# A change to a kernel

A Trainium2 kernel in raw Bass. Each change is traced through the code before it is run; then its result is given, and at the end why.

## The inputs

From the reference program:

~~~python
kernel_name = 'mk_conv_preact_d2_conv_nchw16_35c695'
~~~

The reference program's inputs, by name, type and shape:

~~~text
x: float32 [8, 16, 512, 512]
L0_conv_w_fft_real: float32 [16, 16, 3, 3, 3]
L0_conv_w_fft_imag: float32 [16, 16, 3, 3, 3]
L0_conv_rot_w: float32 [3, 16]
L0_conv_rot_b: float32 [3]
L0_conv_bn_gamma: float32 [3]
L0_conv_bn_beta: float32 [3]
L1_conv_weight: float32 [16, 16, 3, 3]
~~~

## The kernel

This version passes the check below. Parts that the changes do not touch are left out, as marked.

~~~python
from contextlib import ExitStack
import concourse.bass as bass
from concourse import mybir
F32 = mybir.dt.float32
F16 = mybir.dt.float16
BF16 = mybir.dt.bfloat16
ALU = mybir.AluOpType
ACT = mybir.ActivationFunctionType
AX = mybir.AxisListType
B, C, H, W = 8, 16, 512, 512
P = 128
NPIX = H * W
GROUP = 2
K3 = 27
PITCH = W // 2 + 1
TROWS = H // 4 + 1
FOUT = TROWS * PITCH
FIN = (TROWS + 1) * PITCH + 1
BANK = 512
CB = 2
CH = CB * BANK
NFULL = FOUT // CH
NCH = NFULL + 1
TAIL = FOUT - NFULL * CH
TWIN = FIN - NFULL * CH
ROWS_CH = 4
NS = 6
RING = NS * CH
NP = 3
STEPS = 2 * NCH
THIRD = NCH // NP
AHEAD = 6
LAG = 5
HEAD = 5
SUM_LAG = 7
PRIMED = 8
LEAD = 8
GN_EPS, BN_EPS = 1e-5, 1e-5
YS = 16.0
WS = 64.0
QS = 1.0 / (2 * YS) ** 2
PXP = NPIX // P
ACHUNK = 2048
NACH = PXP * C // ACHUNK
ASLOTS = 8
AROUND = 4
ABLK = ACHUNK // P
AS = 2.0 ** -8
_COLS = [("mask_g", 128), ("fold", 16), ("gm", 128), ("rep", 128), ("pair", 16), ("id16", 16),
         ("ones", 128), ("id0", 256), ("id1", 256), ("pmask", 2), ("row0", 1), ("rown", 1),
         ("u", 9), ("v", 9), ("cm", 4), ("sm", 3)]
COL = {}
# ... lines 53 to 56 left out
NCONST = _at
def conv_program(nc, x_pix, x_tiles, wf, rotw, small, w1band, consts, out):
    ctx = ExitStack()
    with ctx:
        def sb(name, shape, dt=F32):
            return ctx.enter_context(nc.sbuf_tensor(name, shape, dt))
        def sem(name):
            return ctx.enter_context(nc.semaphore(name))
        img = sb("img", [P, LEAD + FIN + 1])
        nat = sb("nat", [P, 2, RING + 2], F16)
        shf = sb("shf", [P, NS, 2, CH + 2], F16)
        wc = sb("wc", [P, 2, 2, 2, 2, 64], F16)
        cst = sb("cst", [P, NCONST])
        w32 = sb("w32", [P, 256])
        w132 = sb("w132", [P, 256])
        wtmp = sb("wtmp", [P, 256])
        stats = sb("stats", [P, (CB * NFULL + 1) * 6])
        gnp = sb("gnp", [P, 4, B])
        cur = sb("cur", [P, 2, 4])
        sm = sb("sm", [P, 32])
        smallp = sb("smallp", [P, 9])
        rw = sb("rw", [C, 3])
        wfs = sb("wfs", [2 * K3, 256])
        zc = sb("zc", [P, 320])
        zt = sb("zt", [2 * K3, 9 * B])
        zu = sb("zu", [2 * K3, 9 * B])
        tapsb = sb("tapsb", [9 * B, 256])
        zero = sb("zero", [P, 16], F16)
        zerof = sb("zerof", [P, PITCH])
        eps = sb("eps", [P, 1])
        ps = ctx.enter_context(nc.psum_tensor("ps", [P, 8, 512], F32))
        ahi = nat.rearrange("p f n -> p (f n)")[:, 0:AROUND * ABLK * (P + 2)].rearrange(
            "p (s k c) -> p s k c", s=AROUND, k=ABLK)
        alo = shf.rearrange("p q f n -> p (q f n)")[:, 0:AROUND * ACHUNK].bitcast(BF16).rearrange(
            "p (s k c) -> p s k c", s=AROUND, k=ABLK)
        taps = nc.dram_tensor("taps_scratch", [B, C, 5, 5, C], F32).ap()
        o = LEAD + AHEAD * CH
        apix = img[:, o:o + ASLOTS * ACHUNK].rearrange("p (s n) -> p s n", s=ASLOTS)
        o += ASLOTS * ACHUNK
        gmask = img[:, o:o + B * P].rearrange("p (b q) -> p b q", b=B)
        o += B * P
# ... lines 98 to 106 left out
        def c(name, parts=P):
            a, z = COL[name]
            return cst[0:parts, a:z]
# ... lines 110 to 123 left out
        x_in = [sem(f"x_in{s}") for s in range(NS)]
        w_in = sem("w_in")
        cur_ready = sem("cur_ready")
        y_act = sem("y_act")
        img_wrapped = sem("img_wrapped")
        sums_done = sem("sums_done")
        upper_done = sem("upper_done")
        y_ready = sem("y_ready")
        hi_ready = sem("hi_ready")
        lo_ready = sem("lo_ready")
        shf_in = [sem(f"shf_in{s}") for s in range(NS)]
        w_ready = sem("w_ready")
        pe_done = sem("pe_done")
        evac_done = sem("evac_done")
        st_in = sem("st_in")
        st_pe = sem("st_pe")
        st_var = sem("st_var")
        st_std = sem("st_std")
        out_done = [sem(f"out_done{s}") for s in range(NP)]
        y_raw = sem("y_raw")
        lo_part = sem("lo_part")
# ... lines 145 to 147 left out
        passed = sem("passed")
        def hold(eng, signal, value):
            eng.wait_ge(signal, value)
            eng.sem_inc(passed, 1)
        block = ctx.enter_context(nc.Block())
        def taps_out(eng, b, signal):
            for row in range(3):
                eng.dma_start(taps[b, :, 1 + row, 1:4, :].rearrange("c q o -> q c o"),
                              tapsb[9 * b + 3 * row:9 * b + 3 * row + 3, :].rearrange("q (c o) -> q c o", c=C)
                              ).then_inc(signal, 16)
        def step(b, layer, i, r):
            return b * STEPS + layer * NCH + i * NS + r
        def ring(layer, r):
            return (layer * NCH + r) % NS
        def rounds(b, layer, i, r):
            return b * (STEPS // NS) + i + (layer * NCH + r) // NS
        def shf_count(b, layer, i, r):
            s = ring(layer, r)
            both, lower = [(n + (s == NS - 1)) * 16 for n in (2, 1)]
            used0, used1 = len(range(s, NCH, NS)), len(range((s - NCH) % NS, NCH, NS))
            first = lower if s < HEAD else both
            layer0 = first + both * (used0 - 1)
            before = b * (layer0 + lower * used1)
            k = i + r // NS
            return before + (first + both * k if layer == 0 else layer0 + lower * (k + 1))
        def upper_count(b, layer, i, r):
            return b * (HEAD + NCH) + layer * HEAD + i * NS + r + 1
        def x_count(b, i, r):
            return 16 * (b * (6 if r % NS < 3 else 5) + i + r // NS + 1)
        def by_act(r):
            return r % 3 == 2
        def width_of(n):
            return TAIL if n == NFULL else CH
        def image_after(b):
            return nc.s_assert_within(b + 1, 1, B - 1, skip_runtime_bounds_check_because="b < B - 1 here")
        def image_before(b):
            return nc.s_assert_within(b - 1, 0, B - 1, skip_runtime_bounds_check_because="b > 0 here")
        @block.sync
        def _(sp):
            for dst, src in ((cst[:, :], consts), (rw[:, :], rotw), (smallp[:, :], small),
                             (wfs[:, :], wf), (w132[:, :], w1band)):
                sp.dma_start(dst, src).then_inc(const_in, 16)
            with sp.Fori(0, B) as b:
                with sp.Fori(0, NACH // ASLOTS) as jj:
# ... lines 192 to 203 left out
            def load_weights(b, parts):
                for half in range(2):
                    for r in range(2):
                        if 2 * half + r not in parts:
                            continue
                        for ci in range(2):
                            g = ((half * 2 + r) * 2 + ci) * C
                            for rows, m in (((r, 4), 0),) if half == 0 else (((2 + r, 2), 0), ((r, 2), 128)):
                                sp.dma_start(w32[g:g + C, m:m + 64 * rows[1]].rearrange("c (a m) -> c a m", m=64),
                                             taps[b, :, rows[0]:rows[0] + rows[1], ci:ci + 4, :].rearrange(
                                                 "c a q o -> c a (q o)")).then_inc(w_in, 16)
            taps_out(sp, 0, zdma)
            hold(sp, zdma, 16 * 4)
            load_weights(0, range(4))
            def load_x(b, i, r, width=CH):
                hold(sp, out_done[r % NP], 16 * (b * THIRD + i * 2 + r // NP + 1))
                n = i * NS + r
                sp.dma_start(img[:, bass.ds(LEAD + n * CH, width)], x_tiles[b, :, bass.ds(n * CH, width)]
                             ).then_inc(x_in[r % NS], 16)
            def make_shifted(b, layer, i, r, last=False):
                s = ring(layer, r)
                base, width = s * CH, (TAIL if last else CH) + 1
                hold(sp, lo_ready, step(b, layer, i, r) + (1 if last else 2))
                if layer == 0 and not (type(i) is int and i == 0 and r < HEAD):
                    sp.dma_start(shf[64:128, s, :, 0:width], nat[64:128, :, base:base + width]).then_inc(shf_in[s], 16)
                cuts = [0, width] if s < NS - 1 else [0, min(CH - PITCH, width // 2 if last else CH), width]
                for a, z in zip(cuts[:-1], cuts[1:]):
                    src = (base + PITCH + a) % RING
                    sp.dma_start(shf[0:64, s, :, a:z], nat[0:64, :, src:src + z - a]).then_inc(shf_in[s], 16)
            def store(b, i, r, width=CH):
                hold(sp, evac_done, step(b, 1, i, r) + 1 + PRIMED)
                hold(sp, out_done[r % NP], 16 * (b * THIRD + i * 2 + r // NP + THIRD))
                n = i * NS + r
                sp.dma_start(out[b, :, bass.ds(n * CH, width)], img[:, bass.ds(LEAD + n * CH, width)]
                             ).then_inc(out_done[r % NP], 16)
            def store_late(b, k):
                n = NCH - LAG + k
                store(b, 0, n, width_of(n))
            with sp.Fori(0, B) as b:
                for n in range(NS):
                    make_shifted(b, 0, 0, n)
                    if n < LAG:
                        with sp.If(b > 0):
                            store_late(image_before(b), n)
                    load_x(b, 0, n + AHEAD)
                with sp.Fori(1, 4) as i:
                    for r in range(NS):
                        load_x(b, i, r + AHEAD)
                        make_shifted(b, 0, i, r)
                for n in range(24, NCH):
                    if n + AHEAD < NCH:
                        load_x(b, 0, n + AHEAD, CH if n + AHEAD < NFULL else TWIN)
                    make_shifted(b, 0, 0, n, last=(n == NFULL))
                for n in range(NS):
                    make_shifted(b, 1, 0, n)
                    if n < 4:
                        with sp.If(b < B - 1):
                            if n == 0:
                                hold(sp, w_ready, 2 * b + 2)
                                hold(sp, taps_rest, 16 * 3 * (B - 1))
                            load_weights(image_after(b), (n,))
                    if n >= LAG:
                        store(b, 0, n - LAG)
                with sp.Fori(1, 3) as i:
                    for r in range(NS):
                        make_shifted(b, 1, i, r)
                        if r >= LAG:
                            store(b, i, r - LAG)
                        else:
                            store(b, i - 1, r + NS - LAG)
                for n in range(18, NCH):
                    make_shifted(b, 1, 0, n, last=(n == NFULL))
                    store(b, 0, n - LAG)
                    if n % 2 == 0 and n < 18 + 2 * AHEAD:
                        with sp.If(b < B - 1):
                            load_x(image_after(b), 0, (n - 18) // 2)
            for k in range(LAG):
                store_late(B - 1, k)
            for r in range(NP):
                sp.wait_ge(out_done[r], 16 * (B + 1) * THIRD)
        @block.tensor
        def _(pe):
            pe.sem_inc(pe_done, NS)
            pe.sem_inc(a_gram, AROUND)
            pe.wait_ge(a_zero, 1)
            with pe.Fori(0, B // 2) as bb:
                for h in range(2):
                    b = bb * 2 + h
                    accs = [ps[:, 2 * part + h, 0:P + 1] for part in range(2)]
                    pe.wait_ge(a_mask, b + 1)
                    for acc in accs:
                        nc.tensor.matmul(acc, zerof[:, 0:P], zerof[:, 0:P + 1], start=True, stop=False)
                    with pe.Fori(0, NACH // ASLOTS) as jj:
                        for s in range(ASLOTS):
                            pe.wait_ge(a_lo, b * NACH + jj * ASLOTS + s + 1 + ASLOTS)
                            for q in range(ABLK):
                                rhs = ahi[:, s % AROUND, q, 0:P + 1]
# ... lines 301 to 305 left out
                    mm.then_inc(zpe, 1)
            def mm(out_, lhs, rhs, last=True):
                m = nc.tensor.matmul(out_, lhs, rhs, start=True, stop=True)
                if last:
                    m.then_inc(zpe, 1)
            pe.wait_ge(const_in, 16 * 5)
            pe.wait_ge(zve, Z_SUMS)
            for h in range(2):
                mm(ps[0:C, 2 + h, 0:512], c("fold"), gmask[:, 4 * h:4 * h + 4, :].rearrange("p b q -> p (b q)"), False)
            mm(ps[0:C, 4, 0:B], c("fold"), colsum)
            pe.wait_ge(zve, Z_MOM)
            mm(ps[0:C, 4, 16:32], c("pair", C), zc[0:C, 0:16])
            pe.wait_ge(zve, Z_WA)
            for b in range(B):
                mm(ps[0:C, 4, 64 + 3 * b:67 + 3 * b], gram[:, b, :], zc[0:C, 72 + 3 * b:75 + 3 * b], b == B - 1)
            pe.wait_ge(zve, Z_FORMS)
            mm(ps[:, 5, 0:72], c("ones", C), zc[0:C, 96:168], False)
            mm(ps[:, 5, 128:152], c("rep", C), zc[0:C, 40:64])
            pe.wait_ge(zve, Z_T)
            mm(ps[0:9 * B, 6, 0:256], zt[:, :], wfs[:, :])
            def chunk(b, layer, i, r, width=CH, last=False):
                t = step(b, layer, i, r)
                s = ring(layer, r)
                pe.wait_ge(lo_ready, t + (1 if last else 2))
                pe.wait_ge(evac_done, t + 1 - NP + PRIMED)
                pe.wait_ge(shf_in[s], shf_count(b, layer, i, r))
                if layer == 1 or (type(i) is int and i == 0 and r < HEAD):
                    pe.wait_ge(upper_done, upper_count(b, layer, i, r))
                for q in range((width + BANK - 1) // BANK):
                    w = min(BANK, width - q * BANK)
                    k = 0
                    for whl, xhl in ((0, 0), (1, 0), (0, 1)):
                        for dj in range(2):
                            for kind in range(2):
                                at_ = q * BANK + dj
                                tiles = shf[:, s, xhl, at_:at_ + w] if kind else \
                                    nat[:, xhl, s * CH + at_:s * CH + at_ + w]
                                done = nc.tensor.matmul(
                                    ps[64 * kind:64 * kind + 64, CB * (s % NP) + q, 0:w],
                                    wc[:, layer, whl, kind, dj, :], tiles, start=(k == 0), stop=(k == 5))
                            k += 1
                done.then_inc(pe_done, 1)
            with pe.Fori(0, B) as b:
                for layer in range(2):
                    if layer == 1:
                        pe.wait_ge(st_in, b + 1)
                        nc.tensor.matmul(ps[:, 6, 0:2], c("gm"), sm[:, 2:4], start=True, stop=True).then_inc(st_pe, 1)
                    hold(pe, w_ready, 2 * b + layer + 2)
                    for r in range(NS):
                        chunk(b, layer, 0, r)
                    with pe.Fori(1, 5) as i:
                        for r in range(NS):
                            chunk(b, layer, i, r)
                    for n in range(30, NCH):
                        chunk(b, layer, 0, n, width_of(n), last=(n == NFULL))
        @block.scalar
        def _(act):
            act.sem_inc(evac_done, PRIMED)
            with act.Fori(0, B) as b:
                with act.Fori(0, NACH // ASLOTS) as jj:
                    for s in range(ASLOTS):
                        act.wait_ge(a_in[s], 16 * (b * (NACH // ASLOTS) + jj + 1))
                        act.wait_ge(a_gram, b * NACH + jj * ASLOTS + s + 1)
                        nc.scalar.activation(ahi[:, s % AROUND, :, 0:P], apix[:, s, :].rearrange("p (k c) -> p k c", c=P),
                                             ACT.Identity, scale=AS).then_inc(a_hi, 1)
            act.wait_ge(zve, Z_VAR)
            nc.scalar.activation(zc[0:C, 64:72], zc[0:C, 32:40], ACT.Sqrt).then_inc(zac, 1)
            act.wait_ge(zve, Z_BNVAR)
            nc.scalar.activation(zc[:, 176:179], zc[:, 172:175], ACT.Sqrt).then_inc(zac, 1)
            act.wait_ge(zve, Z_ANGLE)
            nc.scalar.activation(zc[:, 232:240], zc[:, 224:232], ACT.Tanh).then_inc(zac, 1)
            act.wait_ge(zve, Z_COSARG)
            nc.scalar.activation(zc[:, 248:256], zc[:, 240:248], ACT.Sin).then_inc(zac, 1)
            act.wait_ge(zve, Z_PHASE)
            nc.scalar.activation(zc[:, 272:288], zc[:, 256:272], ACT.Sin).then_inc(zac, 1)
            def y0(b, i, r, width=CH):
                if by_act(r):
                    if type(i) is int and i == 0 and r == 2:
                        act.wait_ge(cur_ready, b + 1)
                    hold(act, x_in[r % NS], x_count(b, i, r))
                    chunk = img[:, bass.ds(LEAD + (i * NS + r) * CH, width)]
                    nc.scalar.activation(chunk, chunk, ACT.Identity, bias=cur[:, 0, 3:4], scale=cur[:, 0, 1:2]
                                         ).then_inc(y_act, 1)
            def round_hi(b, layer, i, r, width=CH):
                t = step(b, layer, i, r)
                s = ring(layer, r)
                act.wait_ge(y_ready, t + 1)
                hold(act, pe_done, t + 1)
                nc.scalar.activation(nat[:, 0, s * CH:s * CH + width],
                                     img[:, bass.ds(LEAD + (i * NS + r) * CH, width)], ACT.Identity
                                     ).then_inc(hi_ready, 1)
            def evacuate(b, layer, i, r, width=CH):
                hold(act, pe_done, step(b, layer, i, r) + 1 + NS)
                at_ = CB * (ring(layer, r) % NP)
                banks = ps[:, at_:at_ + CB, :].rearrange("p a b -> p (a b)")
                nc.scalar.activation(img[:, bass.ds(LEAD + (i * NS + r) * CH, width)], banks[:, 0:width],
                                     ACT.Identity, bias=cur[:, layer, 0:1], scale=1.0 / (YS * WS)
                                     ).then_inc(evac_done, 1)
            with act.Fori(0, B) as b:
                for layer in range(2):
                    for n in range(NS):
                        if layer == 0 and n == 0:
                            y0(b, 0, 2)
                        round_hi(b, layer, 0, n)
                        if n >= LAG:
                            evacuate(b, layer, 0, n - LAG)
                        elif layer == 0:
                            with act.If(b > 0):
                                evacuate(image_before(b), 1, 0, NCH - LAG + n, width_of(NCH - LAG + n))
                        if layer == 0 and n > 0:
                            y0(b, 0, n + 2)
                    with act.Fori(1, 5) as i:
                        for r in range(NS):
                            round_hi(b, layer, i, r)
                            if r >= LAG:
                                evacuate(b, layer, i, r - LAG)
                            else:
                                evacuate(b, layer, i - 1, r + NS - LAG)
                            if layer == 0:
                                y0(b, i, r + 2)
                    for n in range(30, NCH):
                        round_hi(b, layer, 0, n, TWIN if n == NFULL else CH)
                        evacuate(b, layer, 0, n - LAG)
                        if layer == 0 and n + 2 < NCH:
                            y0(b, 0, n + 2, TWIN if n + 2 == NFULL else CH)
                    if layer == 0:
                        for n in range(NCH - LAG, NCH):
                            evacuate(b, 0, 0, n, width_of(n))
                        act.wait_ge(st_var, b + 1)
                        nc.scalar.activation(sm[:, 8:9], sm[:, 6:7], ACT.Sqrt, bias=eps[:, 0:1], scale=-QS
                                             ).then_inc(st_std, 1)
            for n in range(NCH - LAG, NCH):
                evacuate(B - 1, 1, 0, n, width_of(n))
        @block.gpsimd
        def _(pool):
            G = nc.gpsimd
            img_rows = img[:, LEAD:LEAD + TROWS * PITCH].rearrange("p (r s) -> p r s", s=PITCH)
            early = (NFULL - 1) * CH // PITCH
            def wrap(b, k, a, z):
                G.tensor_tensor(z, a, z, ALU.add).then_inc(pool_step, 1)
                hold(pool, pool_step, 6 * b + 2 * k + 1)
                return G.tensor_copy(a, z)
            pool.wait_ge(zve, Z_TAPS)
            pool.wait_ge(zdma, 16)
            for b in range(1, B):
                taps_out(pool, b, taps_rest)
            with pool.Fori(0, B) as b:
                for k, (lo, hi) in enumerate(((0, early), (early, TROWS))):
                    pool.wait_ge(sums_done, 2 * b + k + 1)
                    wrap(b, k, img_rows[:, lo:hi, 0], img_rows[:, lo:hi, PITCH - 1]).then_inc(pool_step, 1)
                pool.wait_ge(pool_step, 6 * b + 4)
                wrap(b, 2, img_rows[:, 0, :], img_rows[:, TROWS - 1, :]).then_inc(pool_step, 1)
                pool.wait_ge(pool_step, 6 * b + 6)
                pool.sem_inc(img_wrapped, 1)
        @block.vector
        def _(ve):
            V = nc.vector
# ... lines 463 to 473 left out
            with ve.Fori(0, B // 2) as bb:
                for h in range(2):
                    b = bb * 2 + h
                    with ve.Fori(0, NACH // ASLOTS) as jj:
                        for s in range(ASLOTS):
                            ve.wait_ge(a_hi, b * NACH + jj * ASLOTS + s + 1)
                            V.scalar_tensor_tensor(alo[:, s % AROUND, :, :], apix[:, s, :].rearrange("p (k c) -> p k c", c=P),
                                                   AS, ahi[:, s % AROUND, :, 0:P], ALU.mult, ALU.subtract).then_inc(a_lo, 1)
                    ve.wait_ge(zpe, b + 1)
                    V.tensor_copy(gtmp, ps[:, h, 0:P]).then_inc(a_part, 1)
                    V.tensor_copy(gcol[:, 0:1], ps[:, h, P:P + 1]).then_inc(a_part, 1)
                    ve.wait_ge(a_part, 3 * b + 2)
                    V.scalar_tensor_tensor(gtmp, ps[:, 2 + h, 0:P], 2.0, gtmp, ALU.mult, ALU.add).then_inc(a_part, 1)
                    V.tensor_tensor(colsum[:, bass.ds(b, 1)], ps[:, 2 + h, P:P + 1], gcol[:, 0:1], ALU.add)
                    hold(ve, a_part, 3 * b + 3)
# ... lines 489 to 491 left out
            def link(ins):
                count[0] += 1
                ins.then_inc(zve, 1)
                ve.wait_ge(zve, count[0])
                return count[0]
            pe_steps = [B]
            act_steps = [0]
            def after_pe():
                pe_steps[0] += 1
                ve.wait_ge(zpe, pe_steps[0])
            def after_act():
                act_steps[0] += 1
                ve.wait_ge(zac, act_steps[0])
            def at(k, n):
                assert k == n, (k, n)
# ... lines 507 to 527 left out
            def newton(inv, std, var, tmp):
                link(V.reciprocal(inv, std))
                link(V.tensor_tensor(tmp, inv, inv, ALU.mult))
                link(V.tensor_tensor(tmp, tmp, var, ALU.mult))
                link(V.tensor_scalar(tmp, tmp, -0.5, 1.5, ALU.mult, ALU.add))
                link(V.tensor_tensor(inv, inv, tmp, ALU.mult))
# ... lines 534 to 555 left out
            def bo(a):
                return a.rearrange("p (b o) -> p b o", o=3)
            def ob(a):
                return a.rearrange("p (b o) -> p o b", o=3)
# ... lines 560 to 611 left out
            def by_image(a):
                return a.unsqueeze(2).to_broadcast([n2, B, 9])
            def by_tap(a):
                return a.unsqueeze(1).to_broadcast([n2, B, 9])
# ... lines 616 to 622 left out
            PER_IMAGE = 3 + 1 + 2 + 3 + 1 + 3
            mark = [0]
            def chain(ins, b):
                mark[0] += 1
                ins.then_inc(dve_step, 1)
                ve.wait_ge(dve_step, b * PER_IMAGE + mark[0] + 3)
            def weights(b, layer, w):
                chain(V.scalar_tensor_tensor(wtmp[:, :], c("id0" if layer == 0 else "id1"), cur[:, layer, 2:3], w,
                                             ALU.mult, ALU.add), b)
                for kind in range(2):
                    src = wtmp[:, 128 * kind:128 * kind + 128].rearrange("p (a d m) -> p a d m", a=2, d=2)
                    hi, lo = [wc[:, layer, part, kind].rearrange("p d (a m) -> p a d m", a=2) for part in range(2)]
                    chain(V.tensor_copy(hi, src), b)
                    ins = V.tensor_tensor(lo, src, hi, ALU.subtract)
                ins.then_inc(w_ready, 1)
            def normalize(dst, src, layer):
                return V.tensor_scalar(dst, src, cur[:, layer, 0:1], cur[:, layer, 1:2], ALU.subtract, ALU.mult)
            def split_lo(b, layer, i, r, width=CH):
                s = ring(layer, r)
                ve.wait_ge(hi_ready, step(b, layer, i, r) + 1)
                lo = V.tensor_tensor(nat[:, 1, s * CH:s * CH + width],
                                     img[:, bass.ds(LEAD + (i * NS + r) * CH, width)],
                                     nat[:, 0, s * CH:s * CH + width], ALU.subtract)
                if s == 0:
                    lo.then_inc(lo_part, 1)
                    ve.wait_ge(lo_part, rounds(b, layer, i, r) + 1)
                    V.tensor_copy(nat[:, :, RING:RING + 1], nat[:, :, 0:1]).then_inc(lo_ready, 1)
                else:
                    lo.then_inc(lo_ready, 1)
            def y0(b, i, r, width=CH):
                if by_act(r):
                    return
                ve.wait_ge(x_in[r % NS], x_count(b, i, r))
                chunk = img[:, bass.ds(LEAD + (i * NS + r) * CH, width)]
                normalize(chunk, chunk, 0).then_inc(y_raw, 1)
            def zero_edge(b, i, r, last=False):
                n = i * NS + r
                rows = 3 if last else ROWS_CH
                if by_act(r):
                    ve.wait_ge(y_act, b * THIRD + i * 2 + r // 3 + 1)
                else:
                    ve.wait_ge(y_raw, 2 * (b * THIRD + i * 2 + r // 3) + r % 3 + 1)
                if type(n) is int and n == 0:
                    V.tensor_copy(img[:, LEAD + 1:LEAD + PITCH], zerof[:, 1:PITCH])
                if last:
                    V.tensor_copy(img[:, LEAD + FOUT + 1:LEAD + FOUT + PITCH], zerof[:, 1:PITCH])
                edge = img[:, bass.ds(LEAD + n * (ROWS_CH * PITCH), (rows - 1) * PITCH + 1)]
                V.tensor_copy(edge[:, 0:(rows - 1) * PITCH + 1:PITCH], zero[:, 0:rows]).then_inc(y_ready, 1)
            def mask_row(b, first):
                at_ = LEAD + (0 if first else FOUT - PITCH)
                V.tensor_scalar(img[:, at_:at_ + PITCH], img[:, at_:at_ + PITCH],
                                c("row0" if first else "rown"), None, ALU.mult).then_inc(row_done, 1)
                hold(ve, row_done, 2 * b + (1 if first else 2))
            def mask_columns(b, i, r, last=False):
                ve.wait_ge(evac_done, step(b, 0, i, r) + 1 + PRIMED)
                if last:
                    mask_row(b, False)
                rows = 2 if last else ROWS_CH
                pairs = img[:, bass.ds(LEAD - 1 + (i * NS + r) * (ROWS_CH * PITCH), rows * PITCH)].rearrange(
                    "p (k s) -> p k s", s=PITCH)[:, :, 0:2]
                V.tensor_tensor(pairs, pairs, c("pmask").unsqueeze(1).to_broadcast([P, rows, 2]),
                                ALU.mult).then_inc(col_done, 1)
            def sum_x1(b, i, r, width=CH):
                n = i * NS + r
                ve.wait_ge(col_done, b * NCH + n + 1)
                for k in range((width + BANK - 1) // BANK):
                    w = min(BANK, width - BANK * k)
                    ins = V.bn_stats(stats[:, bass.ds((n * CB + k) * 6, 6)],
                                     img[:, bass.ds(LEAD + n * CH + BANK * k, w)])
                return ins
            def y1(b, i, r, width=CH):
                chunk = img[:, bass.ds(LEAD + (i * NS + r) * CH, width)]
                normalize(chunk, chunk, 1).then_inc(y_ready, 1)
            def copy_upper(b, layer, i, r, width=CH, last=False):
                s = ring(layer, r)
                ve.wait_ge(lo_ready, step(b, layer, i, r) + (1 if last else 2))
                V.tensor_copy(shf[64:128, s, :, 0:width + 1], nat[64:128, :, s * CH:s * CH + width + 1]
                              ).then_inc(upper_done, 1)
            def step0(b, i, r, last=False):
                mask_columns(b, i, r - SUM_LAG)
                y0(b, i, r, TWIN if last else CH)
                sum_x1(b, i, r - SUM_LAG)
                zero_edge(b, i, r, last)
                split_lo(b, 0, i, r - 1)
            with ve.Fori(0, B) as b:
# ... lines 708 to 710 left out
                ve.wait_ge(cur_ready, b + 1)
                for n in range(SUM_LAG):
                    y0(b, 0, n)
                    if n > 0:
                        split_lo(b, 0, 0, n - 1)
                    zero_edge(b, 0, n)
                    if n >= 2:
                        copy_upper(b, 0, 0, n - 2)
                    if n == 1:
                        ve.wait_ge(w_in, 16 * 12 * (b + 1))
                        weights(b, 0, w32[:, :])
                ve.wait_ge(evac_done, step(b, 0, 0, 0) + 1 + PRIMED)
                mask_row(b, True)
                with ve.Fori(0, 4) as i:
                    for r in range(SUM_LAG, SUM_LAG + NS):
                        step0(b, i, r)
                step0(b, 0, 31)
                step0(b, 0, 32, last=True)
                split_lo(b, 0, 0, NFULL, TWIN)
                for n in range(NCH - SUM_LAG, NFULL - 1):
# ... lines 731 to 735 left out
                mask_columns(b, 0, NFULL, last=True)
                sum_x1(b, 0, NFULL, TAIL).then_inc(sums_done, 1)
                hold(ve, sums_done, 2 * b + 2)
                chain(V.bn_aggr(sm[:, 2:4], stats[:, :]), b)
# ... lines 740 to 743 left out
                chain(V.tensor_copy(mean, ps[:, 6, 0:1]), b)
                V.scalar_tensor_tensor(neg, mean, mean, ps[:, 6, 1:2], ALU.mult, ALU.subtract).then_inc(st_var, 1)
                ve.wait_ge(st_var, b + 1)
                chain(V.tensor_scalar(var, neg, -QS, GN_EPS * QS, ALU.mult, ALU.add), b)
# ... lines 748 to 753 left out
                y1(b, 0, 1)
                split_lo(b, 1, 0, 0)
                split_lo(b, 1, 0, 1)
                chain(V.tensor_scalar(cur[:, 1, 2:3], two_q, YS * WS, None, ALU.mult), b)
                weights(b, 1, w132[:, :])
                y1(b, 0, 2)
                copy_upper(b, 1, 0, 0)
                y1(b, 0, 3)
                per_image = mark[0]
                for n in range(2, NS):
                    split_lo(b, 1, 0, n)
                    y1(b, 0, n + 2)
                    copy_upper(b, 1, 0, n - 1)
                with ve.Fori(1, 5) as i:
                    for r in range(NS):
                        split_lo(b, 1, i, r)
                        y1(b, i, r + 2)
                        copy_upper(b, 1, i, r - 1)
                split_lo(b, 1, 0, 30)
                y1(b, 0, NFULL, TWIN)
                copy_upper(b, 1, 0, 29)
                for n in (31, 32):
                    split_lo(b, 1, 0, n, TWIN if n == NFULL else CH)
                    copy_upper(b, 1, 0, n - 1)
                copy_upper(b, 1, 0, NFULL, TAIL, last=True)
            assert per_image == PER_IMAGE, (per_image, PER_IMAGE)
Z_ZPAD = 1
Z_SUMS = 2
Z_MOM = Z_SUMS + 4 + 2
Z_VAR = Z_MOM + 4
Z_WA = Z_VAR + 5 + 3 + 3
Z_FORMS = Z_WA + 1 + 6 + 1
Z_BNVAR = Z_FORMS + 3 + 2 + 3 + 2 + 3 + 2 + 2
Z_ANGLE = Z_BNVAR + 5 + 1 + 3 + 1
Z_COSARG = Z_ANGLE + 1
Z_PHASE = Z_COSARG + 2
Z_T = Z_PHASE + 10 + 6 + 3
Z_TAPS = Z_T + 1
def row_first(band):
    import numpy as np
    return np.ascontiguousarray(band.reshape(P, 2, 2, 2, 32).transpose(0, 1, 3, 2, 4)).reshape(P, 256)
def constants():
    import numpy as np
    k = np.zeros((P, NCONST), np.float32)
    def put(name, a):
        lo, hi = COL[name]
        a = np.asarray(a, np.float32)
        k[0:a.shape[0], lo:hi] = a.reshape(a.shape[0], hi - lo)
# ... lines 802 to 811 left out
    half, r, ci = p // 64, p // 32 % 2, p // 16 % 2
    id0, id1 = np.zeros((P, 2, 2, 64)), np.zeros((P, 2, 2, 64))
    for kind in range(2):
        rows0 = 2 * (half if kind == 0 else 1 - half) + r
        rows1 = 2 * (half if kind == 0 else 1 - half) + 1 - r
        for dj in range(2):
# ... lines 818 to 834 left out
    put("cm", np.tile(np.abs(fs)[:, None] == np.arange(4), (2, 1)))
    put("sm", np.tile((np.abs(fs)[:, None] == np.arange(1, 4)) * np.sign(fs)[:, None], (2, 1)))
# ... lines 837 to 842 left out
    rows = np.zeros((B, 4, 2, C, TROWS + 1, PITCH), np.float32)
# ... lines 844 to 850 left out
    for half in range(2):
# ... lines 852 to 864 left out
def kernel(x, L0_conv_w_fft_real, L0_conv_w_fft_imag, L0_conv_rot_w, L0_conv_rot_b, L0_conv_bn_gamma,
# ... lines 866 to 872 left out
    args = [nc.dram_tensor(name, a.shape, F32, kind="ExternalInput").ap() for name, a in arrays.items()]
    out = nc.dram_tensor("out", (B, P, FOUT), F32, kind="ExternalOutput").ap()
# ... lines 875 to 879 left out
~~~

## The check

Each version is built for the chip and then run in the instruction-level simulator with its race detector on. The run must end, and the outputs must be finite and agree with the reference within bounds. A version can fail by a data race, a semaphore race, a deadlock, NaN or inf, wrong values, a read of memory that it has not written, or a refusal by the build. The simulator fills memory that was never written with NaN and refuses most reads of bytes that still belong to an earlier tile.

## Change 1, to the kernel above

~~~diff
--- before.py
+++ after.py
@@ -24,9 +24,12 @@
 TAIL = FOUT - NFULL * CH
 TWIN = FIN - NFULL * CH
 ROWS_CH = 4
+PASSES = [(whl, xhl, dj) for whl, xhl in ((0, 0), (1, 0), (0, 1)) for dj in range(2)]
 NS = 6
 RING = NS * CH
 NP = 3
+NXT = PITCH + 3
+TRAIL = 2
 STEPS = 2 * NCH
 THIRD = NCH // NP
 AHEAD = 6
@@ -63,8 +66,8 @@
         def sem(name):
             return ctx.enter_context(nc.semaphore(name))
         img = sb("img", [P, LEAD + FIN + 1])
-        nat = sb("nat", [P, 2, RING + 2], F16)
-        shf = sb("shf", [P, NS, 2, CH + 2], F16)
+        nat = sb("nat", [P, 2, RING + NXT], F16)
+        alo = sb("alo", [P, AROUND, ABLK, P], BF16)
         wc = sb("wc", [P, 2, 2, 2, 2, 64], F16)
         cst = sb("cst", [P, NCONST])
         w32 = sb("w32", [P, 256])
@@ -86,8 +89,6 @@
         eps = sb("eps", [P, 1])
         ps = ctx.enter_context(nc.psum_tensor("ps", [P, 8, 512], F32))
         ahi = nat.rearrange("p f n -> p (f n)")[:, 0:AROUND * ABLK * (P + 2)].rearrange(
-            "p (s k c) -> p s k c", s=AROUND, k=ABLK)
-        alo = shf.rearrange("p q f n -> p (q f n)")[:, 0:AROUND * ACHUNK].bitcast(BF16).rearrange(
             "p (s k c) -> p s k c", s=AROUND, k=ABLK)
         taps = nc.dram_tensor("taps_scratch", [B, C, 5, 5, C], F32).ap()
         o = LEAD + AHEAD * CH
@@ -127,13 +128,12 @@
         y_act = sem("y_act")
         img_wrapped = sem("img_wrapped")
         sums_done = sem("sums_done")
-        upper_done = sem("upper_done")
         y_ready = sem("y_ready")
         hi_ready = sem("hi_ready")
         lo_ready = sem("lo_ready")
-        shf_in = [sem(f"shf_in{s}") for s in range(NS)]
         w_ready = sem("w_ready")
         pe_done = sem("pe_done")
+        lower_done = sem("lower_done")
         evac_done = sem("evac_done")
         st_in = sem("st_in")
         st_pe = sem("st_pe")
@@ -161,19 +161,10 @@
             return (layer * NCH + r) % NS
         def rounds(b, layer, i, r):
             return b * (STEPS // NS) + i + (layer * NCH + r) // NS
-        def shf_count(b, layer, i, r):
-            s = ring(layer, r)
-            both, lower = [(n + (s == NS - 1)) * 16 for n in (2, 1)]
-            used0, used1 = len(range(s, NCH, NS)), len(range((s - NCH) % NS, NCH, NS))
-            first = lower if s < HEAD else both
-            layer0 = first + both * (used0 - 1)
-            before = b * (layer0 + lower * used1)
-            k = i + r // NS
-            return before + (first + both * k if layer == 0 else layer0 + lower * (k + 1))
-        def upper_count(b, layer, i, r):
-            return b * (HEAD + NCH) + layer * HEAD + i * NS + r + 1
         def x_count(b, i, r):
             return 16 * (b * (6 if r % NS < 3 else 5) + i + r // NS + 1)
+        def bank_of(n):
+            return CB * (n % 4)
         def by_act(r):
             return r % 3 == 2
         def width_of(n):
@@ -220,16 +211,6 @@
                 n = i * NS + r
                 sp.dma_start(img[:, bass.ds(LEAD + n * CH, width)], x_tiles[b, :, bass.ds(n * CH, width)]
                              ).then_inc(x_in[r % NS], 16)
-            def make_shifted(b, layer, i, r, last=False):
-                s = ring(layer, r)
-                base, width = s * CH, (TAIL if last else CH) + 1
-                hold(sp, lo_ready, step(b, layer, i, r) + (1 if last else 2))
-                if layer == 0 and not (type(i) is int and i == 0 and r < HEAD):
-                    sp.dma_start(shf[64:128, s, :, 0:width], nat[64:128, :, base:base + width]).then_inc(shf_in[s], 16)
-                cuts = [0, width] if s < NS - 1 else [0, min(CH - PITCH, width // 2 if last else CH), width]
-                for a, z in zip(cuts[:-1], cuts[1:]):
-                    src = (base + PITCH + a) % RING
-                    sp.dma_start(shf[0:64, s, :, a:z], nat[0:64, :, src:src + z - a]).then_inc(shf_in[s], 16)
             def store(b, i, r, width=CH):
                 hold(sp, evac_done, step(b, 1, i, r) + 1 + PRIMED)
                 hold(sp, out_done[r % NP], 16 * (b * THIRD + i * 2 + r // NP + THIRD))
@@ -241,7 +222,6 @@
                 store(b, 0, n, width_of(n))
             with sp.Fori(0, B) as b:
                 for n in range(NS):
-                    make_shifted(b, 0, 0, n)
                     if n < LAG:
                         with sp.If(b > 0):
                             store_late(image_before(b), n)
@@ -249,13 +229,9 @@
                 with sp.Fori(1, 4) as i:
                     for r in range(NS):
                         load_x(b, i, r + AHEAD)
-                        make_shifted(b, 0, i, r)
-                for n in range(24, NCH):
-                    if n + AHEAD < NCH:
-                        load_x(b, 0, n + AHEAD, CH if n + AHEAD < NFULL else TWIN)
-                    make_shifted(b, 0, 0, n, last=(n == NFULL))
+                for n in range(24 + AHEAD, NCH):
+                    load_x(b, 0, n, CH if n < NFULL else TWIN)
                 for n in range(NS):
-                    make_shifted(b, 1, 0, n)
                     if n < 4:
                         with sp.If(b < B - 1):
                             if n == 0:
@@ -266,13 +242,11 @@
                         store(b, 0, n - LAG)
                 with sp.Fori(1, 3) as i:
                     for r in range(NS):
-                        make_shifted(b, 1, i, r)
                         if r >= LAG:
                             store(b, i, r - LAG)
                         else:
                             store(b, i - 1, r + NS - LAG)
                 for n in range(18, NCH):
-                    make_shifted(b, 1, 0, n, last=(n == NFULL))
                     store(b, 0, n - LAG)
                     if n % 2 == 0 and n < 18 + 2 * AHEAD:
                         with sp.If(b < B - 1):
@@ -323,41 +297,45 @@
             mm(ps[:, 5, 128:152], c("rep", C), zc[0:C, 40:64])
             pe.wait_ge(zve, Z_T)
             mm(ps[0:9 * B, 6, 0:256], zt[:, :], wfs[:, :])
-            def chunk(b, layer, i, r, width=CH, last=False):
-                t = step(b, layer, i, r)
-                s = ring(layer, r)
-                pe.wait_ge(lo_ready, t + (1 if last else 2))
-                pe.wait_ge(evac_done, t + 1 - NP + PRIMED)
-                pe.wait_ge(shf_in[s], shf_count(b, layer, i, r))
-                if layer == 1 or (type(i) is int and i == 0 and r < HEAD):
-                    pe.wait_ge(upper_done, upper_count(b, layer, i, r))
-                for q in range((width + BANK - 1) // BANK):
-                    w = min(BANK, width - q * BANK)
-                    k = 0
-                    for whl, xhl in ((0, 0), (1, 0), (0, 1)):
-                        for dj in range(2):
+            def quarter(b, layer, k, half, kind, n, q, first, last):
+                whl, xhl, dj = PASSES[k]
+                rows = slice(64 * half, 64 * half + 64)
+                w = min(BANK, width_of(n) - q * BANK)
+                at_ = ring(layer, n) * CH + q * BANK + dj + (PITCH if half != kind and kind else 0)
+                return nc.tensor.matmul(ps[64 * kind:64 * kind + 64, bank_of(n) + q, 0:w],
+                                        wc[rows, layer, whl, kind, dj, :], nat[rows, xhl, at_:at_ + w],
+                                        start=first, stop=last)
+            def layer_of(b, layer):
+                banks = [(n, q) for n in range(NCH) for q in range((width_of(n) + BANK - 1) // BANK)]
+                lowered = (b * 2 + layer) * len(banks)
+                for at_ in range(len(banks) + TRAIL):
+                    if at_ < len(banks):
+                        n, q = banks[at_]
+                        t = step(b, layer, 0, n)
+                        if q == 0:
+                            hold(pe, lo_ready, t + (1 if n == NFULL else 2))
+                            hold(pe, evac_done, t + PRIMED - (0 if n == 0 else 4 if n < 4 else 3))
+                    if at_ >= TRAIL:
+                        hold(pe, lower_done, lowered + at_ - TRAIL + 1)
+                    for k in range(len(PASSES)):
+                        if at_ < len(banks):
                             for kind in range(2):
-                                at_ = q * BANK + dj
-                                tiles = shf[:, s, xhl, at_:at_ + w] if kind else \
-                                    nat[:, xhl, s * CH + at_:s * CH + at_ + w]
-                                done = nc.tensor.matmul(
-                                    ps[64 * kind:64 * kind + 64, CB * (s % NP) + q, 0:w],
-                                    wc[:, layer, whl, kind, dj, :], tiles, start=(k == 0), stop=(k == 5))
-                            k += 1
-                done.then_inc(pe_done, 1)
+                                done = quarter(b, layer, k, 0, kind, n, q, k == 0, False)
+                            if k == len(PASSES) - 1:
+                                done.then_inc(lower_done, 1)
+                        if at_ >= TRAIL:
+                            m, p = banks[at_ - TRAIL]
+                            for kind in range(2):
+                                done = quarter(b, layer, k, 1, kind, m, p, False, k == len(PASSES) - 1)
+                            if k == len(PASSES) - 1 and (m, p + 1) not in banks:
+                                done.then_inc(pe_done, 1)
             with pe.Fori(0, B) as b:
                 for layer in range(2):
                     if layer == 1:
                         pe.wait_ge(st_in, b + 1)
                         nc.tensor.matmul(ps[:, 6, 0:2], c("gm"), sm[:, 2:4], start=True, stop=True).then_inc(st_pe, 1)
                     hold(pe, w_ready, 2 * b + layer + 2)
-                    for r in range(NS):
-                        chunk(b, layer, 0, r)
-                    with pe.Fori(1, 5) as i:
-                        for r in range(NS):
-                            chunk(b, layer, i, r)
-                    for n in range(30, NCH):
-                        chunk(b, layer, 0, n, width_of(n), last=(n == NFULL))
+                    layer_of(b, layer)
         @block.scalar
         def _(act):
             act.sem_inc(evac_done, PRIMED)
@@ -396,7 +374,7 @@
                                      ).then_inc(hi_ready, 1)
             def evacuate(b, layer, i, r, width=CH):
                 hold(act, pe_done, step(b, layer, i, r) + 1 + NS)
-                at_ = CB * (ring(layer, r) % NP)
+                at_ = bank_of(r)
                 banks = ps[:, at_:at_ + CB, :].rearrange("p a b -> p (a b)")
                 nc.scalar.activation(img[:, bass.ds(LEAD + (i * NS + r) * CH, width)], banks[:, 0:width],
                                      ACT.Identity, bias=cur[:, layer, 0:1], scale=1.0 / (YS * WS)
@@ -414,16 +392,7 @@
                                 evacuate(image_before(b), 1, 0, NCH - LAG + n, width_of(NCH - LAG + n))
                         if layer == 0 and n > 0:
                             y0(b, 0, n + 2)
-                    with act.Fori(1, 5) as i:
-                        for r in range(NS):
-                            round_hi(b, layer, i, r)
-                            if r >= LAG:
-                                evacuate(b, layer, i, r - LAG)
-                            else:
-                                evacuate(b, layer, i - 1, r + NS - LAG)
-                            if layer == 0:
-                                y0(b, i, r + 2)
-                    for n in range(30, NCH):
+                    for n in range(NS, NCH):
                         round_hi(b, layer, 0, n, TWIN if n == NFULL else CH)
                         evacuate(b, layer, 0, n - LAG)
                         if layer == 0 and n + 2 < NCH:
@@ -646,7 +615,7 @@
                 if s == 0:
                     lo.then_inc(lo_part, 1)
                     ve.wait_ge(lo_part, rounds(b, layer, i, r) + 1)
-                    V.tensor_copy(nat[:, :, RING:RING + 1], nat[:, :, 0:1]).then_inc(lo_ready, 1)
+                    V.tensor_copy(nat[:, :, RING:RING + NXT], nat[:, :, 0:NXT]).then_inc(lo_ready, 1)
                 else:
                     lo.then_inc(lo_ready, 1)
             def y0(b, i, r, width=CH):
@@ -693,11 +662,6 @@
             def y1(b, i, r, width=CH):
                 chunk = img[:, bass.ds(LEAD + (i * NS + r) * CH, width)]
                 normalize(chunk, chunk, 1).then_inc(y_ready, 1)
-            def copy_upper(b, layer, i, r, width=CH, last=False):
-                s = ring(layer, r)
-                ve.wait_ge(lo_ready, step(b, layer, i, r) + (1 if last else 2))
-                V.tensor_copy(shf[64:128, s, :, 0:width + 1], nat[64:128, :, s * CH:s * CH + width + 1]
-                              ).then_inc(upper_done, 1)
             def step0(b, i, r, last=False):
                 mask_columns(b, i, r - SUM_LAG)
                 y0(b, i, r, TWIN if last else CH)
@@ -714,8 +678,6 @@
                     if n > 0:
                         split_lo(b, 0, 0, n - 1)
                     zero_edge(b, 0, n)
-                    if n >= 2:
-                        copy_upper(b, 0, 0, n - 2)
                     if n == 1:
                         ve.wait_ge(w_in, 16 * 12 * (b + 1))
                         weights(b, 0, w32[:, :])
@@ -757,25 +719,19 @@
                 chain(V.tensor_scalar(cur[:, 1, 2:3], two_q, YS * WS, None, ALU.mult), b)
                 weights(b, 1, w132[:, :])
                 y1(b, 0, 2)
-                copy_upper(b, 1, 0, 0)
                 y1(b, 0, 3)
                 per_image = mark[0]
                 for n in range(2, NS):
                     split_lo(b, 1, 0, n)
                     y1(b, 0, n + 2)
-                    copy_upper(b, 1, 0, n - 1)
                 with ve.Fori(1, 5) as i:
                     for r in range(NS):
                         split_lo(b, 1, i, r)
                         y1(b, i, r + 2)
-                        copy_upper(b, 1, i, r - 1)
                 split_lo(b, 1, 0, 30)
                 y1(b, 0, NFULL, TWIN)
-                copy_upper(b, 1, 0, 29)
                 for n in (31, 32):
                     split_lo(b, 1, 0, n, TWIN if n == NFULL else CH)
-                    copy_upper(b, 1, 0, n - 1)
-                copy_upper(b, 1, 0, NFULL, TAIL, last=True)
             assert per_image == PER_IMAGE, (per_image, PER_IMAGE)
 Z_ZPAD = 1
 Z_SUMS = 2
~~~

### Trace

1. Hunks in order.
   - Constants: adds `PASSES` (6 entries), `NXT = PITCH + 3` = 260 and `TRAIL = 2`.
   - Buffers: `nat` grows to RING+260 columns, `shf` goes, and `alo` becomes its own BF16 tensor.
   - Semaphores: drops `upper_done` and `shf_in`, adds `lower_done`.
   - Helpers: drops `shf_count` and `upper_count`, adds `bank_of(n) = CB * (n % 4)`.
   - SP: `make_shifted` and all its calls go; `load_x`, `store` and `load_weights` stay.
   - PE: `chunk` is replaced by `quarter` and `layer_of`, unrolled, on 8 banks.
   - ACT: `evacuate` uses `bank_of(r)` and the layer loop is unrolled.
   - DVE: the ring copy widens to NXT, and `copy_upper` and its calls go.

2. Shapes. FOUT = 129*257 = 33153, NFULL = 32, NCH = 33, TAIL = 385, FIN = 33411, TWIN = 643, RING = 6144. Per partition, `shf` frees 6*2*1026*2 = 24624 B. `alo` takes 4*16*128*2 = 16384 B and `nat` grows by 2*258*2 = 1032 B, so space shrinks. `ahi` needs 8320 of the 12808 flat elements of `nat`. The visible writer of `alo`, `V.scalar_tensor_tensor(alo[:, s % AROUND, :, :]`, keeps its shape; its PE reader is partly left out.

3. Does `quarter` read what `shf` held? The old `shf[0:64]` was `nat[0:64]` shifted by PITCH, and the old `shf[64:128]` was `nat[64:128]` unshifted. The new offset `PITCH if half != kind and kind else 0` gives PITCH only for half 0, kind 1. These agree, and the weights split along the same rows.

4. Reach of the reads. For slot 5, q = 1, dj = 1, the end is 5120+512+1+257+512 = 6402, against 6404 allocated. Columns 6144..6401 come from `V.tensor_copy(nat[:, :, RING:RING + NXT], nat[:, :, 0:NXT])`, whose completion raises `lo_ready` for the slot-0 chunk. The PE waits `lo_ready` at t+2, which covers chunk n+1. Chunk 32 reads 385+1+257 = 643 = TWIN columns and waits t+1. Both close.

5. Reuse of `nat`. `hold(act, pe_done, t + 1)` with `pe.sem_inc(pe_done, NS)` means chunks through t-6 are finished. Chunk t replaces slot t-6, whose last reader is chunk t-6 itself; t-7 only looks ahead into it. The extension is replaced when s = 0, and its old reader was t-7. `done.then_inc(pe_done, 1)` sits on the last upper matmul of a chunk, after its lower ones. The Trainium skill (TensorE page) says matmuls complete in program order, so this holds.

6. PSUM banks. Sequence index at_ runs 0..64 over banks at_ % 8. Lower work on at_ runs beside upper work on at_-2, a different bank. The PSUM page warns that two row tiles writing one bank and quadrant collide. For the same bank, `hold(pe, lower_done, lowered + at_ - TRAIL + 1)` separates lower from upper: at_ = 2 waits for 1, and at_ = 66 waits for 65. The increments per layer are 65 and `lowered` steps by 65. Kinds 0 and 1 use partitions 0-63 and 64-127, hence different quadrants. Only the first lower pass has start, so the upper pass accumulates on set bits.

7. Bank release. For n >= 4, the wait t+8-3 says chunk t-4 is evacuated, which was the same bank pair. For n = 0 the previous occupant of bank 0 is chunk 32, t-1, and the wait is t+8. For n = 1, 2, 3 the occupants are 29, 30, 31, each t-5, and the wait t+8-4 fits. At b = 0, n = 0 the wait is 8, met by PRIMED.

8. Bank 6 also carries the statistics matmul. Its read by DVE precedes `weights(b, 1, ...)`, whose `w_ready` the PE holds on before layer 1. `st_in` orders it after chunk 31's evacuation, as the sums need every chunk evacuated. No conflict.

9. Can the new PE trail deadlock? ACT at `round_hi(n)` needs chunk n-6 finished. That needs lower work of chunk n-5, hence low parts through n-4, all rounded earlier. `evacuate(n-5)` needs chunk n-4's lower work and the low part of n-3, which DVE makes in step n-2 after evacuation of n-9. Across an image, n = 0 wants all 33 evacuated; ACT reaches chunk 32 at n = 4, whose `round_hi` needs only old chunk 31 finished. No cycle.

10. Removed block on SP: which waits left with it? `make_shifted` contained `hold(sp, lo_ready, step(b, layer, i, r) + (1 if last else 2))`. In the old loop, the load of n+6 followed `make_shifted` of n-1, holding `lo_ready` >= n+1 within image 0. That says chunk n had been processed, so its input wait was over before the same `x_in[n % 6]` was raised again.

11. What does `load_x` hold on now? Only `hold(sp, out_done[r % NP], 16 * (b * THIRD + i * 2 + r // NP + 1))`. In image 0, chunk 6 asks out_done[0] >= 48, chunk 12 asks 80 and chunk 18 asks 112. The first `store` asks for 16*11 = 176 before it increments anything, and the last wait is 16*(B+1)*THIRD. So 176 per semaphore comes from unprinted code; where is not shown.

12. Does image 1 need that unseen line? At b = 1, chunk 6 asks out_done[0] >= 16*(11+2+1) = 224 and chunk 12 asks 16*(11+4+1) = 256. Image 0's `store` calls for chunks 0, 3, 6, 9 and 12 raise it from 176 to 256. SP's last store of image 0 before the boundary is chunk 27; the hold of `store(b, 0, 15)` already asks 16*(5+11) = 256, so chunk 12's store has landed. After `store_late(..., 0..4)` interleaved with loads 6..10, then load 11, the `Fori(1, 4)` issues load 12 with a hold long satisfied. Nothing between load 6 and load 12 waits for load 6 to land or for its consumer.

13. Could `store_late` close it? `store_late(0, 4)` waits for evacuation of old chunk 32, and ACT performs that after `round_hi(b, 0, 0, 4)`. That proves new chunks up to about 4 were read, not chunk 6. The second pair, loads 12 and 18, has even fewer holds between them: 18 asks 16*(11+6+1) = 288, met by old stores.

14. Consequence. `x_in[0]` then has loads 6 and 12 of image 1 in flight together. DVE's `ve.wait_ge(x_in[r % NS], x_count(b, i, r))` for chunk 6 wants 16*(6+1+1) = 128. Load 12's engine completions can help reach 128 while part of load 6 is missing. The DMA page warns of precisely this: two DMAs in flight on one semaphore let an intermediate threshold pass early, and completion is not FIFO per issuing engine. Sharing one SP queue therefore does not rescue it. ACT's hold on `x_in[2]` for chunk 8, against load 14, is the same case.

15. Remaining SP places. `load_weights` for the next image keeps `hold(sp, w_ready, 2 * b + 2)`, and its `w_in` wait is for a full total of 12 DMAs, so sharing is harmless. `store` waits for the preceding store on its `out_done`. Loads of chunks 0..5 for the next image follow stores that imply old chunks were consumed. Early overwriting of `img` is covered by `out_done` for b > 0; for b = 0 the preparation views are partly left out.

16. Weighing. The ring, bank, row-tile and accumulation changes hold up. The fault is the lost pacing of input loads: waits on `x_in[s]` that increments of two different loads can meet. It exists whatever the timing, since no edge orders them; a stale read of `img` would be its effect, so the semaphore finding should be met first. The forecast is a semaphore race, with some room for a checker that treats one queue's DMAs as ordered.

Verdict before the run: it fails with a semaphore race (chance of passing: 16 in 100).

### Result

The version failed with a semaphore race.

~~~text
SemaphoreRace: DVE (I-7241) waits for semaphore $121 x_in0 >= 32, which can be met by SP (I-257) (incremented it to 32) and also by SP (I-436) (incremented it to 64): on hardware the wait may pass after either.
~~~

## Trying a fix

Steps 10 to 14 found this. The message shows the case already in image 0: DVE's wait `x_in0 >= 32` is for chunk 6, SP I-257 is load 6, and I-436 at 64 is load 18 from `Fori(1, 4)`. A repair must order each reload of a semaphore after chunk n-6's input wait.

~~~diff
--- before.py
+++ after.py
@@ -208,4 +208,6 @@
             load_weights(0, range(4))
             def load_x(b, i, r, width=CH):
+                if r >= AHEAD:
+                    hold(sp, lo_ready, step(b, 0, i, r - AHEAD) + 1)
                 hold(sp, out_done[r % NP], 16 * (b * THIRD + i * 2 + r // NP + 1))
                 n = i * NS + r
~~~

Load n now waits for the low part of chunk n-6, which DVE makes after the input wait on the same `x_in`, whether DVE or ACT held it. That is the count that `make_shifted` of chunk n-7 gave. Loads 0 to 5 of later images follow layer 1 stores and need no hold. No cycle appears: the low part of chunk m needs loads only through m+1. The remaining risk is a second fault in the PSUM or ring rewrite, hidden until now. Chance of passing: 77 in 100.

The patched version passed the check.

The run confirms that the hold in `load_x` removes the race and that no other fault shows in the simulator; the patched version was not run on a chip. The patch cures the fault and gives up no part of the change. The text before the run says that a repair must follow chunk n-6's input wait; following the increments which that wait counted would also do. The comparison with `make_shifted` of chunk n-7 fails for load 6, which followed `make_shifted(b, 0, 0, 0)` with a count one higher. The phrase "needs loads only through m+1" is also false. For m = 0, ACT runs `y0(b, 0, 2)` before `round_hi`, so load 2 is needed; its issue has no `lo_ready` hold, so no cycle follows.

## Why change 1 failed

The deciding rule is on the Trainium skill's DMA page: a semaphore shared by DMAs in flight can reach a threshold through the later DMA's engine completions, so a later load that the wait on the earlier one does not count has to follow that wait or the increments which it counted. Before the change, the `lo_ready` hold in `make_shifted` gave the first order. On a chip, DVE could read partly loaded `img`; this was not run.

The trace in hindsight. The forecast was right. Steps 10 and 11 decided it: the `lo_ready` hold left with `make_shifted`, and the `out_done` hold does not replace it. Steps 12 to 14 work the pair out in image 1, where printed stores supply the counts above 176; the message reports the same fault earlier, in image 0. Steps 11 and 12 rest on left-out code for the 176 itself. The result settles that those holds do not order load 18 after DVE's wait for chunk 6. The patched version keeps the new ring, bank and `lower_done` code, so the changes examined in steps 4 to 9 met no objection in the simulator.

To carry over. When a change deletes a block from a DMA-issuing queue, list the waits inside it and check that each later load sharing a semaphore, unless the wait on the earlier load counts it too, still follows that wait or the increments which it counted, in the first image as well as in later ones.
